# A change to a kernel

A Trainium2 kernel in raw Bass. Each change is traced through the code before it is run; then its result is given, and at the end why.

## The inputs

From the reference program:

~~~python
kernel_name = 'mk_perceiver_d1_seqx_r8_2c7224'
~~~

The reference program's inputs, by name, type and shape:

~~~text
x: float32 [64, 64, 128]
ctx_1024: float32 [64, 128, 128]
mask_Bx1x1xS2_ik0: int32 [64, 1, 1, 128]
L0_xattn_Wq: float32 [128, 128]
L0_xattn_bq: float32 [128]
L0_xattn_Wk: float32 [128, 128]
L0_xattn_bk: float32 [128]
L0_xattn_Wv: float32 [128, 128]
L0_xattn_bv: float32 [128]
L0_xattn_Wo: float32 [128, 128]
L0_xattn_bo: float32 [128]
L0_attn_Wq: float32 [128, 512]
L0_attn_Wk: float32 [128, 512]
L0_attn_Wv: float32 [128, 128]
L0_attn_Wg: float32 [128, 128]
L0_attn_Wgk1: float32 [128, 16]
L0_attn_Wgk2: float32 [16, 512]
L0_attn_bgk2: float32 [512]
L0_attn_Wo: float32 [128, 128]
L0_attn_gnw: float32 [32]
L0_ffn_router_w: float32 [128, 8]
L0_ffn_router_b: float32 [8]
L0_ffn_w1: float32 [8, 128, 1024]
L0_ffn_w2: float32 [8, 512, 128]
~~~

## The kernel

This version passes the check below. Parts that the changes do not touch are left out, as marked.

~~~python
from contextlib import ExitStack
import concourse.bass as bass
from concourse import mybir
F32 = mybir.dt.float32
BF16 = mybir.dt.bfloat16
I32 = mybir.dt.int32
ALU = mybir.AluOpType
ACT = mybir.ActivationFunctionType
AX = mybir.AxisListType
P = 128
B, SQ, D = 64, 64, 128
SK = 128
# ... lines 13 to 16 left out
NT = B * SQ // P
# ... lines 18 to 20 left out
def cross_attention(nc, rows, xres, ident, wts, slots, later, x, ctx_in, mask, Wq, bq, Wk, bk, Wv, bv, Wo, bo, ident_in, heads_in):
# ... lines 22 to 24 left out
    with ExitStack() as ctx:
        def sb(name, shape, dt=F32):
            return ctx.enter_context(nc.sbuf_tensor(name, shape, dt))
        def psum(name):
            return ctx.enter_context(nc.psum_tensor(name, [P, 512], F32))
# ... lines 30 to 52 left out
        on = sb("on", [P, 2, 64])
# ... lines 54 to 70 left out
        def run(eng, step, tail):
            for i in range(3):
                step(i, i % 2)
            with eng.Fori(3, NT - 3, 2) as i:
                step(i, 1)
                step(i + 1, 0)
            for i in range(NT - 3, NT):
                step(i, i % 2)
            tail(NT)
        def from_(i, k):
            return not isinstance(i, int) or i >= k
        def has(i, k):
            return not isinstance(i, int) or i + k < NT
# ... lines 84 to 104 left out
        def _(pool):
# ... lines 106 to 117 left out
            def power(i, p):
                pool.wait_ge(s["veps_ready"], i + 1)
                nc.gpsimd.tensor_tensor(rstd[:, p:p + 1], veps[:, p:p + 1], halfs[:, :], ALU.pow).then_inc(s["rstd_ready"], 1)
            def prepare(i, p):
# ... lines 122 to 126 left out
                nc.gpsimd.tensor_tensor(xres[:, bass.ds(i, 1), :], xres[:, bass.ds(i, 1), :],
                                        bor[:, :].rearrange("p (n d) -> p n d", n=1), ALU.add).then_inc(s["residual_ready"], 1)
# ... lines 129 to 155 left out
        def _(act):
# ... lines 157 to 172 left out
            def evacuate(i, u):
# ... lines 174 to 177 left out
                nc.scalar.activation(pts[:, u, :], PT[u % 2][:, :], ACT.Copy).then_inc(s["pt_out"], 1)
            def turned_out(i, p):
                act.wait_ge(s["turned"], i + 1)
                if from_(i, 2):
                    act.wait_ge(s["q_ready"], i - 1)
                nc.scalar.activation(xt[:, p, :], TB[:, 0:384], ACT.Copy).then_inc(s["turned_out"], 1)
# ... lines 184 to 188 left out
            def q_out(i, p):
                act.wait_ge(s["q_ready"], i + 1)
# ... lines 191 to 193 left out
            def ot_out(i):
                act.wait_ge(s["ot_ready"], i + 1)
                if from_(i, 1):
                    act.wait_ge(s["y_ready"], i)
                nc.scalar.activation(ot[:, :, :, :], KO[0:64, 256:512].rearrange("p (b t q) -> p t b q", b=2, t=2),
                                     ACT.Copy).then_inc(s["ot_out"], 1)
            def step(i, p):
# ... lines 201 to 205 left out
                if has(i, 1):
                    turned_out(i + 1, 1 - p)
                exp(i, 1)
                if has(i, 1):
# ... lines 210 to 212 left out
                if has(i, 1):
# ... lines 214 to 218 left out
            def tail(i):
                evacuate(i - 1, 2)
                ot_out(i - 2)
                evacuate(i - 1, 3)
                ot_out(i - 1)
            turned_out(0, 0)
            k_out(0, 0)
            q_out(0, 0)
            run(act, step, tail)
        @block.vector
        def _(dve):
# ... lines 230 to 245 left out
            def aggregate(i, p):
                nc.vector.bn_aggr(aggr[:, p, :], stats[:, p, :]).then_inc(s["aggr_ready"], 1)
                dve.wait_ge(s["aggr_ready"], i + 1)
                nc.vector.tensor_scalar(veps[:, p:p + 1], aggr[:, p, 1:2], EPS, None, ALU.add).then_inc(s["veps_ready"], 1)
            def scale(i, p):
                dve.wait_ge(s["rstd_ready"], i + 1)
                if from_(i, 2):
                    dve.wait_ge(s["turned"], i - 1)
                nc.vector.tensor_scalar(xn[:, p, :].rearrange("p (n d) -> p n d", n=1), xres[:, bass.ds(i, 1), :],
                                        aggr[:, p, 0:1], rstd[:, p:p + 1], ALU.subtract, ALU.mult).then_inc(s["xn_ready"], 1)
            def kv_out(i, p):
# ... lines 257 to 259 left out
                for b in range(2):
                    nc.vector.tensor_tensor(vx[:, p, b, :, 0:16],
                                            VY[:, P * b:P * b + P].rearrange("p (j w) -> p j w", j=8),
                                            bvr[:, :].rearrange("p (j w) -> p j w", j=8), ALU.add).then_inc(s["kv_out"], 1)
            def divide(i):
                dve.wait_ge(s["pv_ready"], NU * (i + 1))
                if from_(i, 1):
                    dve.wait_ge(s["ot_ready"], i)
                nc.vector.reciprocal(rc[:, :].rearrange("p (b j a) -> p b j a", b=2, j=8), o_ps[:, :, :, 16:17]).then_inc(s["rc_ready"], 1)
                dve.wait_ge(s["rc_ready"], i + 1)
                for t in range(2):
                    r = slice(64 * t, 64 * t + 64)
                    nc.vector.tensor_tensor(on[r, :, :].rearrange("p b (j d) -> p b j d", j=8), o_ps[r, :, :, 8 * t:8 * t + 8],
                                            rc[r, :].rearrange("p (b j a) -> p b j a", b=2, j=8).broadcast_to([64, 2, 8, 8]),
                                            ALU.mult).then_inc(s["on_ready"], 1)
            def add(i):
                dve.wait_ge(s["y_ready"], i + 1)
                dve.wait_ge(s["residual_ready"], i + 1)
                nc.vector.tensor_tensor(xres[:, bass.ds(i, 1), :], VY[:, 256:384].rearrange("p (n d) -> p n d", n=1),
                                        xres[:, bass.ds(i, 1), :], ALU.add).then_inc(s["x1_ready"], 1)
            def step(i, p):
                unit(i, 0)
                unit(i, 1)
                if from_(i, 2):
                    add(i - 2)
                if has(i, 2):
                    norm(i + 2, p)
                unit(i, 2)
                if has(i, 2):
# ... lines 289 to 291 left out
                if has(i, 1):
                    kv_out(i + 1, 1 - p)
                if has(i, 2):
                    scale(i + 2, p)
                unit(i, 3)
            def tail(i):
                add(i - 2)
                divide(i - 1)
                add(i - 1)
            dve.wait_ge(const_in, 16 * NCONST)
            dve.wait_ge(ones_set, 4)
            for i in range(2):
                norm(i, i)
                aggregate(i, i)
                scale(i, i)
            kv_out(0, 0)
            run(dve, step, tail)
        @block.tensor
        def _(pe):
# ... lines 311 to 328 left out
            def turn_prob(i, u):
# ... lines 330 to 333 left out
                for c in range(4):
                    last = nc.tensor.transpose(PT[u % 2][:, c * P:c * P + P], prob[:, u, c * P:c * P + P], ident[:, :])
                last.then_inc(s["pt_ready"], 1)
            def values(i, u, p):
# ... lines 338 to 341 left out
                if u == 0 and from_(i, 1):
                    pe.wait_ge(s["on_ready"], 2 * i)
# ... lines 344 to 348 left out
            def turn(i, p):
                pe.wait_ge(s["xn_ready"], i + 1)
                pe.wait_ge(tile_in[p], 48 * (half(i, p) + 1))
                if from_(i, 1):
                    pe.wait_ge(s["q_out"], i)
                for b in range(2):
                    nc.tensor.transpose(TB[:, b * P:b * P + P], cin[:, p, b, :], ident[:, :])
                nc.tensor.transpose(TB[:, 256:384], xn[:, p, :], ident[:, :]).then_inc(s["turned"], 1)
            def keys_values(i, p):
                pe.wait_ge(s["turned_out"], i + 1)
# ... lines 359 to 369 left out
            def queries(i, p):
                pe.wait_ge(s["turned_out"], i + 1)
                nc.tensor.matmul(TB[:, 384:512], wq[:, :], xt[:, p, 256:384], start=True, stop=True).then_inc(s["q_ready"], 1)
            def output_divided(i):
                pe.wait_ge(s["on_ready"], 2 * (i + 1))
                pe.wait_ge(s["k_out"], (i + 3) if has(i, 2) else NT)
            def turn_output(i):
                for b in range(2):
                    last = nc.tensor.transpose(KO[0:64, 256 + b * P:384 + b * P], on[:, b, :], ident[:, :])
                last.then_inc(s["ot_ready"], 1)
            def project(i):
                pe.wait_ge(s["ot_out"], i + 1)
                pe.wait_ge(s["kv_out"], 2 * (i + 3) if has(i, 2) else 2 * NT)
                for t in range(2):
                    last = nc.tensor.matmul(VY[:, 256:384], ot[:, t, :, :].rearrange("p b q -> p (b q)"), wo2[:, t, :],
                                            start=(t == 0), stop=(t == 1))
                last.then_inc(s["y_ready"], 1)
            def step(i, p):
# ... lines 388 to 395 left out
                if has(i, 1):
                    turn(i + 1, 1 - p)
                logits(i, 1, p)
                if has(i, 1):
                    queries(i + 1, 1 - p)
                if from_(i, 2):
                    project(i - 2)
# ... lines 403 to 405 left out
                if has(i, 1):
# ... lines 407 to 414 left out
            def tail(i):
# ... lines 416 to 421 left out
                project(i - 2)
# ... lines 423 to 425 left out
                project(i - 1)
            pe.wait_ge(const_in, 16 * NCONST)
            pe.wait_ge(ones_set, 4)
            turn(0, 0)
            keys_values(0, 0)
            queries(0, 0)
            run(pe, step, tail)
def linear_attention(nc, xres, ident, wts):
    HG, DK, DV, LR = 4, 128, 32, 16
    NB = B * SQ // 512
    T4 = 512 // P
    with ExitStack() as ctx:
        def sb(name, shape, dt=F32):
            return ctx.enter_context(nc.sbuf_tensor(name, shape, dt))
        def psum(name):
            return ctx.enter_context(nc.psum_tensor(name, [P, 512], F32))
        def sem(name):
            return ctx.enter_context(nc.semaphore(name))
        xt = sb("g_xt", [D, NB, 512])
        xs = sb("g_xs", [D, 512])
        low = sb("g_low", [LR + 1, NB, 512])
        val = sb("g_val", [P, NB, T4, P])
        silu = sb("g_silu", [P, NB, 512])
# ... lines 449 to 452 left out
        neg, mag = (sb("g_" + n, [P, 2, 512]) for n in ("neg", "mag"))
        cum, grow, decay = (sb("g_" + n, [P, 2, 512]) for n in ("cum", "grow", "decay"))
        qg, ki, am = (sb("g_" + n, [P, 2, 512]) for n in ("qg", "ki", "am"))
        gneg, gmag = sb("g_gneg", [P, 512]), sb("g_gmag", [P, 512])
# ... lines 457 to 482 stand in the diff
            return t[:, bass.ds(c, 1), :].rearrange("p a n -> p (a n)")
        @block.gpsimd
        def _(pool):
            nc.gpsimd.memset(halfs[:, :], -0.5).then_inc(s["set_up"], 1)
            nc.gpsimd.memset(low[:, :, :], 1.0).then_inc(s["set_up"], 1)
# ... lines 488 to 491 left out
            def keep(c):
                pool.wait_ge(s["turned_out"], c + 1)
                nc.gpsimd.tensor_copy(cols(xt, c), xs[:, :]).then_inc(s["x_kept"], 1)
            def power(c):
                pool.wait_ge(s["veps_ready"], c + 1)
                nc.gpsimd.tensor_tensor(rstd[:, :], veps[:, :], halfs[:, 0:T4], ALU.pow).then_inc(s["rstd_ready"], 1)
            def total(n, par):
                pool.wait_ge(s["log_ready"], n + 1)
                nc.gpsimd.tensor_tensor(neg[:, par, :], neg[:, par, :], mag[:, par, :], ALU.add).then_inc(s["tot_ready"], 1)
            def gate_total(c):
                pool.wait_ge(s["glog_ready"], c + 1)
                nc.gpsimd.tensor_tensor(gneg[:, :], gneg[:, :], gmag[:, :], ALU.add).then_inc(s["gsum_ready"], 1)
            def rms_power(c):
                pool.wait_ge(s["meps_ready"], c + 1)
# ... lines 506 to 531 stand in the diff
                act.wait_ge(s["turned"], c + 1)
                if from_(c, 1):
                    act.wait_ge(s["v_ready"], c)
                    act.wait_ge(s["x_kept"], c)
                nc.scalar.activation(xs[:, :], T[:, :], ACT.Copy).then_inc(s["turned_out"], 1)
            def low_out(c):
                act.wait_ge(s["low_ready"], c + 1)
                nc.scalar.activation(low[0:LR, bass.ds(c, 1), :].rearrange("p a n -> p (a n)"), T[0:LR, :], ACT.Copy).then_inc(s["low_out"], 1)
            def v_out(c):
                act.wait_ge(s["v_ready"], c + 1)
                nc.scalar.activation(val[:, bass.ds(c, 1), :, :].rearrange("p a t n -> p (a t n)"), V[:, :], ACT.Copy).then_inc(s["v_out"], 1)
            def front(n, par):
# ... lines 544 to 551 stand in the diff
                nc.scalar.activation(mag[:, par, :], mag[:, par, :], ACT.Ln, bias=1.0).then_inc(s["log_ready"], 1)
            def back(n, par):
                act.wait_ge(s["cum_ready"], n + 1)
                if not isinstance(n, int) or n >= 2:
                    act.wait_ge(s["ki_ready"], n - 1)
                nc.scalar.activation(decay[:, par, :], cum[:, par, :], ACT.Exp, scale=-1.0 / 16).then_inc(s["decay_ready"], 1)
                nc.scalar.activation(grow[:, par, :], cum[:, par, :], ACT.Exp, scale=1.0 / 16).then_inc(s["grow_ready"], 1)
            def gate_front(c):
                act.wait_ge(s["gate_ready"], c + 1)
                if from_(c, 1):
                    act.wait_ge(s["silu_ready"], c)
                nc.scalar.activation(gneg[:, :], T[:, :], ACT.Relu, scale=-1.0)
                nc.scalar.activation(gmag[:, :], T[:, :], ACT.Abs).then_inc(s["gmag_ready"], 1)
                act.wait_ge(s["gmag_ready"], c + 1)
                nc.scalar.activation(gmag[:, :], gmag[:, :], ACT.Exp, scale=-1.0).then_inc(s["gexp_ready"], 1)
                act.wait_ge(s["gexp_ready"], c + 1)
                nc.scalar.activation(gmag[:, :], gmag[:, :], ACT.Ln, bias=1.0).then_inc(s["glog_ready"], 1)
# ... lines 569 to 609 stand in the diff
                for t in range(T4):
                    last = nc.vector.bn_stats(stats[:, t, :], xres[:, bass.ds(c * T4 + t, 1), :].rearrange("p n d -> p (n d)"))
                last.then_inc(s["stats_ready"], 1)
                dve.wait_ge(s["stats_ready"], c + 1)
            def aggregate(c):
# ... lines 615 to 618 left out
                nc.vector.tensor_scalar(veps[:, :], aggr[:, :, 1], EPS, None, ALU.add).then_inc(s["veps_ready"], 1)
            def unit(n, par, c):
                dve.wait_ge(s["decay_ready"], n + 1)
                dve.wait_ge(s["q_ready"], n + 1)
                if not isinstance(n, int) or n >= 2:
                    dve.wait_ge(s["a_ready"], n - 1)
                nc.vector.scalar_tensor_tensor(out=qg[:, par, :], in0=Q[:, :], scalar=DK ** -0.5, in1=decay[:, par, :],
# ... lines 626 to 641 stand in the diff
                                          A[:, :].rearrange("p (t i) -> p t i", t=T4)).then_inc(s["am_ready"], 1)
            def make_silu(c):
                dve.wait_ge(s["gsig_ready"], c + 1)
                nc.vector.tensor_tensor(cols(silu, c), T[:, :], gneg[:, :], ALU.mult).then_inc(s["silu_ready"], 1)
            def mean_square(c):
                dve.wait_ge(s["sq_ready"], c + 1)
                nc.vector.tensor_reduce(ms[:, :], sq[:, :].rearrange("p (a v) -> p a v", v=DV), AX.X, ALU.add).then_inc(s["ms_ready"], 1)
                dve.wait_ge(s["ms_ready"], c + 1)
# ... lines 650 to 658 stand in the diff
                dve.wait_ge(s["ot_ready"], c + 1)
# ... lines 660 to 666 stand in the diff
                xb = xres[:, bass.ds(c * T4, T4), :]
                nc.vector.tensor_tensor(xb, V[:, :].rearrange("p (t n) -> p t n", t=T4), xb, ALU.add).then_inc(s["x2_ready"], 1)
            def scale(c):
                dve.wait_ge(s["rstd_ready"], c + 1)
                if from_(c, 1):
                    dve.wait_ge(s["turned"], c)
                for t in range(T4):
                    last = nc.vector.tensor_scalar(xn[:, t:t + 1, :], xres[:, bass.ds(c * T4 + t, 1), :],
                                                   aggr[:, t, 0:1], rstd[:, t:t + 1], ALU.subtract, ALU.mult)
                last.then_inc(s["xn_ready"], 1)
# ... lines 677 to 708 stand in the diff
                gate(c - 1)
                add(c - 1)
            dve.wait_ge(s["set_up"], NSET)
            dve.wait_ge(wts["loaded"], wts["nload"])
            for c in range(2):
                norm(c)
                aggregate(c)
                scale(c)
            make_silu(0)
            scan(0, 0)
            run(dve, step, tail)
        @block.tensor
# ... lines 721 to 729 stand in the diff
                last.then_inc(s["turned"], 1)
            def gate_low_rank(c):
                pe.wait_ge(s["turned_out"], c + 1)
                nc.tensor.matmul(T[0:LR, :], wts["wgk1"][:, :], xs[:, :], start=True, stop=True).then_inc(s["low_ready"], 1)
# ... lines 734 to 759 stand in the diff
                pe.wait_ge(s["ki_ready"], n + 1)
                if not isinstance(n, int) or n >= 1:
                    pe.wait_ge(s["am_ready"], n)
                for t in range(T4):
                    r = slice(t * P, t * P + P)
                    last = nc.tensor.matmul(A[:, r], ki[:, par, r], qg[:, par, r], start=True, stop=True)
                last.then_inc(s["a_ready"], 1)
# ... lines 767 to 773 stand in the diff
                                            start=True, stop=True)
# ... lines 775 to 790 stand in the diff
                last.then_inc(s["y_ready"], 1)
# ... lines 792 to 817 stand in the diff
                products(HG * c - 1, 1)
                outputs(HG * c - 2, 0, c - 1, 2)
                project(c - 2)
                outputs(HG * c - 1, 1, c - 1, 3)
                turn_output(c - 1)
                project(c - 1)
            pe.wait_ge(s["set_up"], NSET)
# ... lines 825 to 834 stand in the diff
    NS = (B * SQ + NE * (P - 1)) // P
    FC = F // P
    DEEP = 6
    NB, T4 = NT // 4, 4
    out_rows = out.rearrange("b s d -> (b s) d")
    slot_rows = slots.rearrange("(n p) w -> n p w", p=P)
    with ExitStack() as ctx:
        def sb(name, shape, dt=F32):
            return ctx.enter_context(nc.sbuf_tensor(name, shape, dt))
        def psum(name):
            return ctx.enter_context(nc.psum_tensor(name, [P, 512], F32))
# ... lines 846 to 864 left out
        XT, AT, Y, LG = psum("eXT"), psum("eAT"), psum("eY"), psum("eLG")
        HA, HG = [psum("eHA0"), psum("eHA1")], [psum("eHG0"), psum("eHG1")]
        s = {n: sem("e_" + n) for n in (
            "set_up", "stats_ready", "aggr_ready", "veps_ready", "rstd_ready", "xn_ready", "turned", "turned_out",
            "logits_ready", "route", "exp_ready", "ranks_ready", "chain", "sorted", "scattered", "rest_in", "who_ready",
            "sx_turned", "sx_out", "h_ready", "silu_ready", "act_ready", "at_ready", "at_out", "y_ready", "fin_ready",
# ... lines 871 to 873 left out
        def run(eng, step, tail):
            for j in range(DEEP):
                step(j, j, 0)
            with eng.Fori(1, (NS - 1) // DEEP, 1) as r:
                for b in range(DEEP):
                    step(r * DEEP + b, b, r)
            for j in range(NS - (NS - 1) % DEEP - 1, NS):
                step(j, j % DEEP, j // DEEP)
            tail(NS)
        def from_(j, k):
            return j >= k if isinstance(j, int) else True
        def has(j, k):
            return j + k < NS if isinstance(j, int) else True
        @block.sync
        def _(sp):
# ... lines 889 to 893 left out
            run(sp, load, lambda j: None)
        @block.gpsimd
        def _(pool):
# ... lines 897 to 899 left out
            for c in range(NB):
# ... lines 901 to 921 left out
            run(pool, store, all_stored)
        @block.scalar
        def _(act):
            for c in range(NB):
# ... lines 926 to 928 left out
                nc.scalar.activation(xt[:, :], XT[:, :], ACT.Copy).then_inc(s["turned_out"], 1)
# ... lines 930 to 932 left out
            def turned_out(j, p):
                act.wait_ge(s["sx_turned"], j + 1)
                if from_(j, 2):
                    act.wait_ge(s["h_ready"], j - 1)
                nc.scalar.activation(sxt[:, p, :], XT[:, 0:P], ACT.Copy).then_inc(s["sx_out"], 1)
            def silu(j, p):
# ... lines 939 to 941 left out
                nc.scalar.activation(act_a[:, p, :], HA[p][:, :], ACT.Silu).then_inc(s["silu_ready"], 1)
            def at_out(j, p):
# ... lines 944 to 946 left out
                nc.scalar.activation(act_t[:, p, :, :], AT[:, :].rearrange("p (c k) -> p c k", c=FC), ACT.Copy).then_inc(s["at_out"], 1)
            def step(j, b, r):
                p = b % 2
                if has(j, 1):
                    turned_out(j + 1, 1 - p)
                if from_(j, 1):
                    at_out(j - 1, 1 - p)
                silu(j, p)
            turned_out(0, 0)
            run(act, step, lambda j: at_out(j - 1, (NS - 1) % 2))
        @block.vector
        def _(dve):
            for c in range(NB):
# ... lines 960 to 967 left out
                nc.vector.tensor_scalar(veps[:, :], aggr[:, :, 1], EPS, None, ALU.add).then_inc(s["veps_ready"], 1)
# ... lines 969 to 980 left out
            dve.wait_ge(s["logits_ready"], NB)
            then(nc.vector.tensor_tensor(lg[:, :, :], LG[:, 0:NT * NE].rearrange("p (t e) -> p t e", e=NE),
                                         over(wts["rb"][:, :].rearrange("p (a e) -> p a e", a=1), [P, NT, NE]), ALU.add))
# ... lines 984 to 995 left out
            then(nc.vector.tensor_reduce(ssum[:, :], ex[:, :, :], AX.X, ALU.add))
# ... lines 997 to 999 left out
            then(nc.vector.tensor_tensor_scan(inc[:, :, :].rearrange("p e t -> p (e t)"), wts["again"][:, :],
                                              cnt[:, :, :].rearrange("p e t -> p (e t)"), 0.0, ALU.mult, ALU.add))
            then(nc.vector.tensor_scalar(numi[:, :], inc[:, :, NT - 1], float(P - 1), None, ALU.add))
            then(nc.vector.tensor_scalar(numi[:, :], numi[:, :], 7, None, ALU.arith_shift_right))
            then(nc.vector.tensor_copy(num[:, :], numi[:, :]))
            then(nc.vector.tensor_tensor_scan(ends[:, :], ones[:, :], num[:, :], 0.0, ALU.mult, ALU.add))
            then(nc.vector.tensor_tensor(base[:, :], ends[:, :], num[:, :], ALU.subtract))
            then(nc.vector.tensor_tensor(start[:, :, :].rearrange("p t e -> p e t"), inc[:, :, :], cnt[:, :, :], ALU.subtract))
            then(nc.vector.scalar_tensor_tensor(out=start[:, :, :], in0=over(base[:, :].rearrange("p (a e) -> p a e", a=1), [P, NT, NE]),
                                                scalar=float(P), in1=start[:, :, :], op0=ALU.mult, op1=ALU.add))
            then(nc.vector.tensor_tensor(start[:, :, :], LG[:, 0:256].rearrange("p (t e) -> p t e", e=NE), start[:, :, :], ALU.add))
            then(nc.vector.tensor_tensor(start[:, :, :], start[:, :, :], hot[:, :, :], ALU.mult))
            then(nc.vector.tensor_reduce(pos[:, :], start[:, :, :], AX.X, ALU.add))
# ... lines 1013 to 1015 left out
            then(nc.vector.tensor_reduce(who[:, :], below[:, :, :], AX.X, ALU.add))
            nc.vector.tensor_scalar(whoi[:, :], who[:, :], float(NE - 1), None, ALU.min).then_inc(s["who_ready"], 1)
            def gate(j, p):
                dve.wait_ge(s["silu_ready"], j + 1)
                if from_(j, 2):
                    dve.wait_ge(s["at_ready"], j - 1)
                nc.vector.tensor_tensor(act_h[:, p, :], HG[p][:, :], act_a[:, p, :], ALU.mult).then_inc(s["act_ready"], 1)
            def finish(j, b, r):
# ... lines 1024 to 1027 left out
                nc.vector.scalar_tensor_tensor(out=fin[:, b, :], in0=Y[:, 0:D], scalar=sx[:, b, 2 * D + 1:2 * D + 2],
                                               in1=sx[:, b, D:2 * D], op0=ALU.mult, op1=ALU.add).then_inc(s["fin_ready"], 1)
            def step(j, b, r):
                if from_(j, 2):
                    finish(j - 2, (b - 2) % DEEP, r if b >= 2 else r - 1)
                gate(j, b % 2)
            def tail(j):
                finish(j - 2, (NS - 2) % DEEP, (NS - 2) // DEEP)
                finish(j - 1, (NS - 1) % DEEP, (NS - 1) // DEEP)
            run(dve, step, tail)
        @block.tensor
        def _(pe):
            for c in range(NB + 1):
                if c < NB:
                    pe.wait_ge(s["xn_ready"], c + 1)
                    if c:
                        pe.wait_ge(s["turned_out"], c)
                    for t in range(T4):
                        last = nc.tensor.transpose(XT[:, t * P:t * P + P], rows[:, c * T4 + t, 0:D], ident[:, :])
                    last.then_inc(s["turned"], 1)
                if c < NB:
                    pe.wait_ge(s["turned_out"], c + 1)
# ... lines 1050 to 1054 left out
            nc.tensor.matmul(LG[:, 0:256], wts["before"][:, :], hot[:, :, :].rearrange("p t e -> p (t e)"), start=True, stop=True)
# ... lines 1056 to 1058 left out
            def turn(j, b, r):
                pe.wait_ge(sx_in[b], 16 * (r + 1))
                if from_(j, 1):
                    pe.wait_ge(s["sx_out"], j)
                nc.tensor.transpose(XT[:, 0:P], sx[:, b, 0:D], ident[:, :]).then_inc(s["sx_turned"], 1)
            def up(j, p):
# ... lines 1065 to 1070 left out
                nc.tensor.matmul(HG[p][:, :], sxt[:, p, :], wts["w1"][:, bass.ds(e, 1), F:2 * F].rearrange("p a f -> p (a f)"),
                                 start=True, stop=True).then_inc(s["h_ready"], 1)
            def turn_act(j, p):
# ... lines 1074 to 1076 left out
                for f in range(FC):
                    last = nc.tensor.transpose(AT[:, f * P:f * P + P], act_h[:, p, f * P:f * P + P], ident[:, :])
# ... lines 1079 to 1088 left out
            def step(j, b, r):
                p = b % 2
                if has(j, 1):
                    turn(j + 1, (b + 1) % DEEP, r if b < DEEP - 1 else r + 1)
                up(j, p)
                if from_(j, 1):
                    turn_act(j - 1, 1 - p)
                if from_(j, 2):
                    down(j - 2, p)
            def tail(j):
                down(j - 2, (NS - 2) % 2)
                turn_act(j - 1, (NS - 1) % 2)
                down(j - 1, (NS - 1) % 2)
            turn(0, 0, 0)
            run(pe, step, tail)
def layer(nc, t, out):
# ... lines 1105 to 1107 left out
    with ExitStack() as ctx:
# ... lines 1109 to 1112 left out
        ident = sb("ident", [P, P])
        wts = {"wq": sb("a_wq", [D, 512]), "wk": sb("a_wk", [D, 512]), "wv": sb("a_wv", [D, P]), "wg": sb("a_wg", [D, P]),
               "wo": sb("a_wo", [P, D]), "wgk1": sb("a_wgk1", [D, 16]), "wgk2": sb("a_wgk2", [17, 512]), "gnw": sb("a_gnw", [P, 1]),
               "causal": sb("causal", [P, P], I32), "w1": sb("w1", [D, NE, 2 * F]), "w2": sb("w2", [P, NE, F // P, D]),
               "rw": sb("rw", [D, NE]), "rb": sb("rb", [P, NE]), "order": sb("order", [P, NE]), "again": sb("again", [P, NE * NT]),
               "before": sb("before", [P, P]), "all": sb("all", [P, P]), "tiles": sb("tiles", [P, NS]),
               "token": sb("token", [P, NT], I32)}
        later = [(wts[k][:, :], t["L0_attn_" + n]) for k, n in (("wq", "Wq"), ("wk", "Wk"), ("wv", "Wv"), ("wg", "Wg"), ("wo", "Wo"), ("wgk1", "Wgk1"))]
        later += [(wts["wgk2"][0:16, :], t["L0_attn_Wgk2"]), (wts["wgk2"][16:17, :], t["L0_attn_bgk2"].rearrange("(a n) -> a n", a=1))]
        later += [(wts["gnw"][32 * h:32 * h + 32, :], t["L0_attn_gnw"].rearrange("(p a) -> p a", a=1)) for h in range(4)]
# ... lines 1123 to 1130 left out
        cross_attention(nc, rows, xres, ident, wts, slots, later, t["x"], t["ctx_1024"], t["mask_Bx1x1xS2_ik0"],
                        *(t["L0_xattn_" + n] for n in ("Wq", "bq", "Wk", "bk", "Wv", "bv", "Wo", "bo")), t["ident"], t["heads"])
        linear_attention(nc, xres, ident, wts)
        experts(nc, rows, xres, ident, wts, slots, out)
# ... lines 1135 to 1159 left out
~~~

## The check

Each version is built for the chip and then run in the instruction-level simulator with its race detector on. The run must end, and the outputs must be finite and agree with the reference within bounds. A version can fail by a data race, a semaphore race, a deadlock, NaN or inf, wrong values, a read of memory that it has not written, or a refusal by the build. The simulator fills memory that was never written with NaN and refuses most reads of bytes that still belong to an earlier tile. The race detector takes semaphore waits and drains, with what follows from them, as order. Queue order serves between TensorE's matmuls and transposes, except in the row-tile case below; on another engine it does not order a compute instruction's write after an earlier compute instruction's read, whatever the distance. It also counts as data races, when nothing orders them, two engines on one PSUM bank and 32-partition quadrant, reads included; two matmuls from different row tiles of one tiling mode into one bank and quadrant; and two Pool instructions in which different Q7 cores both read or both write the same 16 partitions, the cores being counted from each operand's start partition. A wait on an engine's compute instruction covers its earlier compute instructions. Most reads of SBUF or PSUM bytes last written under another tensor's name are refused, padding included.

## Change 1, to the kernel above

~~~diff
--- before.py
+++ after.py
@@ -457,26 +457,25 @@
         sq, on, og = sb("g_sq", [P, 512]), sb("g_on", [P, 512]), sb("g_og", [P, 512])
         ms, meps, rms = sb("g_ms", [P, 16]), sb("g_meps", [P, 16]), sb("g_rms", [P, 16])
         halfs = sb("g_halfs", [P, 16])
-        Z = [psum("gZ0"), psum("gZ1")]
-        Q, K, A, O, T, V = (psum("g" + n) for n in "QKAOTV")
+        Z, Q, K, A, O, T, U, V = (psum("g" + n) for n in "ZQKAOTUV")
         s = {n: sem("g_" + n) for n in (
             "set_up", "x_kept", "stats_ready", "aggr_ready", "veps_ready", "rstd_ready", "xn_ready", "turned", "turned_out", "low_ready",
             "low_out", "v_ready", "v_out", "gate_ready", "gmag_ready", "gexp_ready", "glog_ready", "gsum_ready", "gsig_ready",
             "silu_ready", "z_ready", "mag_ready", "exp_ready", "log_ready", "tot_ready", "cum_ready", "grow_ready",
-            "decay_ready", "q_ready", "k_ready", "qg_ready", "ki_ready", "a_ready", "am_ready", "o_ready", "sq_ready",
+            "decay_ready", "q_ready", "k_ready", "qg_ready", "ki_ready", "a_ready", "am_ready", "o_ready", "o_out", "sq_ready",
             "ms_ready", "meps_ready", "rms_ready", "on_ready", "ot_ready", "og_ready", "y_ready", "x2_ready")}
         NSET = 7
         block = ctx.enter_context(nc.Block())
         def run(eng, step, tail):
-            step(0)
-            step(1)
-            with eng.Fori(2, NB - 2, 1) as c:
+            for c in range(3):
+                step(c)
+            with eng.Fori(3, NB - 2, 1) as c:
                 step(c)
             step(NB - 2)
             step(NB - 1)
             tail(NB)
         def from_(c, k):
-            return c >= k if isinstance(c, int) else k <= 2
+            return c >= k if isinstance(c, int) else k <= 3
         def has(c, k):
             return c + k < NB if isinstance(c, int) else k <= 2
         def cols(t, c):
@@ -506,26 +505,23 @@
                 nc.gpsimd.tensor_tensor(rms[:, :], meps[:, :], halfs[:, :], ALU.pow).then_inc(s["rms_ready"], 1)
             def step(c):
                 for h in range(HG):
-                    if h < 2 or has(c, 1):
-                        total(HG * c + h + 2, h % 2)
+                    if h == 3 and from_(c, 1):
+                        rms_power(c - 1)
+                    if h == 0 or has(c, 1):
+                        total(HG * c + h + 3, (h + 1) % 2)
                     if h == 0 and has(c, 1):
                         keep(c + 1)
                     if h == 1 and has(c, 2):
                         power(c + 2)
-                    if h == 2:
-                        if from_(c, 1):
-                            rms_power(c - 1)
-                        if has(c, 1):
-                            gate_total(c + 1)
-            def tail(c):
-                rms_power(c - 1)
+                    if h == 2 and has(c, 1):
+                        gate_total(c + 1)
             power(0)
             keep(0)
             gate_total(0)
-            total(0, 0)
-            total(1, 1)
+            for n in range(3):
+                total(n, n % 2)
             power(1)
-            run(pool, step, tail)
+            run(pool, step, lambda c: rms_power(c - 1))
         @block.scalar
         def _(act):
             def turned_out(c):
@@ -544,8 +540,8 @@
                 act.wait_ge(s["z_ready"], n + 1)
                 if not isinstance(n, int) or n >= 2:
                     act.wait_ge(s["cum_ready"], n - 1)
-                nc.scalar.activation(neg[:, par, :], Z[par][:, :], ACT.Relu, scale=-1.0)
-                nc.scalar.activation(mag[:, par, :], Z[par][:, :], ACT.Abs).then_inc(s["mag_ready"], 1)
+                nc.scalar.activation(neg[:, par, :], Z[:, :], ACT.Relu, scale=-1.0)
+                nc.scalar.activation(mag[:, par, :], Z[:, :], ACT.Abs).then_inc(s["mag_ready"], 1)
                 act.wait_ge(s["mag_ready"], n + 1)
                 nc.scalar.activation(mag[:, par, :], mag[:, par, :], ACT.Exp, scale=-1.0).then_inc(s["exp_ready"], 1)
                 act.wait_ge(s["exp_ready"], n + 1)
@@ -569,41 +565,43 @@
             def gate_sigmoid(c):
                 act.wait_ge(s["gsum_ready"], c + 1)
                 nc.scalar.activation(gneg[:, :], gneg[:, :], ACT.Exp, scale=-1.0).then_inc(s["gsig_ready"], 1)
-            def square(c):
+            def o_out(c):
                 act.wait_ge(s["o_ready"], HG * (c + 1))
                 if from_(c, 1):
+                    act.wait_ge(s["ot_ready"], c)
                     act.wait_ge(s["ms_ready"], c)
-                nc.scalar.activation(sq[:, :], O[:, :], ACT.Square).then_inc(s["sq_ready"], 1)
+                nc.scalar.activation(on[:, :], O[:, :], ACT.Copy).then_inc(s["o_out"], 1)
+                act.wait_ge(s["o_out"], c + 1)
+                nc.scalar.activation(sq[:, :], on[:, :], ACT.Square).then_inc(s["sq_ready"], 1)
             def step(c):
                 for h in range(HG):
                     n = HG * c + h
-                    if h < 2 or has(c, 1):
-                        front(n + 2, h % 2)
-                    if h == 1 and from_(c, 1):
-                        square(c - 1)
+                    if h == 1 and has(c, 1):
+                        low_out(c + 1)
+                    if h == 3 and has(c, 1):
+                        v_out(c + 1)
                     if h < 3 or has(c, 1):
                         back(n + 1, (h + 1) % 2)
-                    if has(c, 1):
-                        if h == 0:
-                            turned_out(c + 1)
-                        if h == 1:
-                            low_out(c + 1)
-                        if h == 2:
-                            gate_front(c + 1)
-                        if h == 3:
-                            v_out(c + 1)
-                            gate_sigmoid(c + 1)
-            def tail(c):
-                square(c - 1)
+                    if h == 0 and has(c, 1):
+                        turned_out(c + 1)
+                    if h == 2 and from_(c, 1):
+                        o_out(c - 1)
+                    if h == 0 or has(c, 1):
+                        front(n + 3, (h + 1) % 2)
+                    if h == 2 and has(c, 1):
+                        gate_front(c + 1)
+                    if h == 3 and has(c, 1):
+                        gate_sigmoid(c + 1)
             turned_out(0)
             low_out(0)
+            front(0, 0)
             gate_front(0)
             v_out(0)
             gate_sigmoid(0)
-            front(0, 0)
             front(1, 1)
             back(0, 0)
-            run(act, step, tail)
+            front(2, 0)
+            run(act, step, lambda c: o_out(c - 1))
         @block.vector
         def _(dve):
             def norm(c):
@@ -626,16 +624,16 @@
                                                op0=ALU.mult, op1=ALU.mult).then_inc(s["qg_ready"], 1)
                 dve.wait_ge(s["grow_ready"], n + 1)
                 dve.wait_ge(s["k_ready"], n + 1)
+                if not isinstance(n, int) or n >= 1:
+                    dve.wait_ge(s["a_ready"], n)
+                if not isinstance(n, int) or n >= 3:
+                    dve.wait_ge(s["o_ready"], n - 2)
                 nc.vector.tensor_tensor(ki[:, par, :], K[:, :], grow[:, par, :], ALU.mult).then_inc(s["ki_ready"], 1)
             def scan(n, par):
                 dve.wait_ge(s["tot_ready"], n + 1)
                 if not isinstance(n, int) or n >= 2:
                     dve.wait_ge(s["grow_ready"], n - 1)
                 nc.vector.tensor_tensor_scan(cum[:, par, :], reset[:, :], neg[:, par, :], 0.0, ALU.mult, ALU.add).then_inc(s["cum_ready"], 1)
-            def mask_waits(n):
-                dve.wait_ge(s["a_ready"], n + 1)
-                if not isinstance(n, int) or n >= 2:
-                    dve.wait_ge(s["o_ready"], n - 1)
             def mask(n, par):
                 nc.vector.copy_predicated(am[:, par, :].rearrange("p (t i) -> p t i", t=T4),
                                           wts["causal"][:, :].rearrange("p (a i) -> p a i", a=1).broadcast_to([P, T4, P]),
@@ -650,9 +648,7 @@
                 nc.vector.tensor_scalar(meps[:, :], ms[:, :], 1.0 / DV, EPS, ALU.mult, ALU.add).then_inc(s["meps_ready"], 1)
             def over_rms(c):
                 dve.wait_ge(s["rms_ready"], c + 1)
-                if from_(c, 1):
-                    dve.wait_ge(s["ot_ready"], c)
-                nc.vector.tensor_tensor(on[:, :].rearrange("p (a v) -> p a v", v=DV), O[:, :].rearrange("p (a v) -> p a v", v=DV),
+                nc.vector.tensor_tensor(on[:, :].rearrange("p (a v) -> p a v", v=DV), on[:, :].rearrange("p (a v) -> p a v", v=DV),
                                         rms[:, :].rearrange("p (a b) -> p a b", b=1).broadcast_to([P, 16, DV]),
                                         ALU.mult).then_inc(s["on_ready"], 1)
             def gate(c):
@@ -660,7 +656,7 @@
                 dve.wait_ge(s["silu_ready"], c + 1)
                 if from_(c, 1):
                     dve.wait_ge(s["y_ready"], c)
-                nc.vector.scalar_tensor_tensor(out=og[:, :], in0=T[:, :], scalar=wts["gnw"][:, :], in1=cols(silu, c),
+                nc.vector.scalar_tensor_tensor(out=og[:, :], in0=U[:, :], scalar=wts["gnw"][:, :], in1=cols(silu, c),
                                                op0=ALU.mult, op1=ALU.mult).then_inc(s["og_ready"], 1)
             def add(c):
                 dve.wait_ge(s["y_ready"], c + 1)
@@ -677,32 +673,34 @@
             def step(c):
                 for h in range(HG):
                     n = HG * c + h
+                    if h < 3 or has(c, 1):
+                        scan(n + 1, (h + 1) % 2)
                     unit(n, h % 2, c)
                     if h > 0 or from_(c, 1):
-                        mask_waits(n - 1)
-                    if h < 3 or has(c, 1):
-                        scan(n + 1, (h + 1) % 2)
-                    if h > 0 or from_(c, 1):
                         mask(n - 1, (h + 1) % 2)
-                    if h == 1 and from_(c, 2):
-                        add(c - 2)
-                    if h == 2 and from_(c, 1):
-                        mean_square(c - 1)
-                        over_rms(c - 1)
-                    if h == 3:
-                        if has(c, 1):
-                            make_silu(c + 1)
-                        if from_(c, 1):
-                            gate(c - 1)
+                    if h == 0 and from_(c, 2):
+                        gate(c - 2)
                     if h == 0 and has(c, 2):
                         norm(c + 2)
                     if h == 1 and has(c, 2):
                         aggregate(c + 2)
-                    if h == 2 and has(c, 2):
-                        scale(c + 2)
+                    if h == 2:
+                        if has(c, 2):
+                            scale(c + 2)
+                        if from_(c, 1):
+                            mean_square(c - 1)
+                    if h == 3:
+                        if from_(c, 1):
+                            over_rms(c - 1)
+                        if has(c, 1):
+                            make_silu(c + 1)
+                        if from_(c, 2):
+                            add(c - 2)
             def tail(c):
-                mask_waits(HG * c - 1)
+                dve.wait_ge(s["a_ready"], HG * c)
+                dve.wait_ge(s["o_ready"], HG * c - 2)
                 mask(HG * c - 1, 1)
+                gate(c - 2)
                 add(c - 2)
                 mean_square(c - 1)
                 over_rms(c - 1)
@@ -721,9 +719,7 @@
         def _(pe):
             def turn(c):
                 pe.wait_ge(s["xn_ready"], c + 1)
-                if from_(c, 3) or not isinstance(c, int):
-                    pe.wait_ge(s["og_ready"], c - 2)
-                elif from_(c, 1):
+                if from_(c, 1):
                     pe.wait_ge(s["silu_ready"], c)
                 for t in range(T4):
                     last = nc.tensor.transpose(T[:, t * P:t * P + P], xn[:, t, :], ident[:, :])
@@ -734,26 +730,27 @@
             def gate_values(c):
                 pe.wait_ge(s["low_out"], c + 1)
                 nc.tensor.matmul(T[:, :], wts["wg"][:, :], xs[:, :], start=True, stop=True).then_inc(s["gate_ready"], 1)
-                if from_(c, 3) or not isinstance(c, int):
-                    pe.wait_ge(s["x2_ready"], c - 2)
-                elif from_(c, 1):
+                if from_(c, 4) or not isinstance(c, int):
+                    pe.wait_ge(s["x2_ready"], c - 3)
+                if from_(c, 1):
                     pe.wait_ge(s["v_out"], c)
                 for t in range(T4):
                     last = nc.tensor.matmul(V[:, t * P:t * P + P], xs[:, t * P:t * P + P], wts["wv"][:, :], start=True, stop=True)
                 last.then_inc(s["v_ready"], 1)
-            def log_gates(n, par, c, h):
-                nc.tensor.matmul(Z[par][:, :], wts["wgk2"][:, h * P:h * P + P], cols(low, c), start=True, stop=True).then_inc(s["z_ready"], 1)
-            def queries_keys(n, c, h):
+            def log_gates(c, h):
+                nc.tensor.matmul(Z[:, :], wts["wgk2"][:, h * P:h * P + P], cols(low, c), start=True, stop=True).then_inc(s["z_ready"], 1)
+            def queries(n, c, h):
                 if h == 0:
                     pe.wait_ge(s["x_kept"], c + 1)
                 if not isinstance(n, int) or n >= 1:
                     pe.wait_ge(s["qg_ready"], n)
                 nc.tensor.matmul(Q[:, :], wts["wq"][:, h * P:h * P + P], cols(xt, c), start=True, stop=True).then_inc(s["q_ready"], 1)
+            def keys(n, c, h):
                 if not isinstance(n, int) or n >= 1:
                     pe.wait_ge(s["ki_ready"], n)
-                if h < 2 or has(c, 1):
-                    pe.wait_ge(s["mag_ready"], n + 1)
-                    if h == 2:
+                if h == 0 or has(c, 1):
+                    pe.wait_ge(s["mag_ready"], n + 3)
+                    if h == 1:
                         pe.wait_ge(s["low_out"], c + 2)
                 nc.tensor.matmul(K[:, :], wts["wk"][:, h * P:h * P + P], cols(xt, c), start=True, stop=True).then_inc(s["k_ready"], 1)
             def products(n, par):
@@ -767,7 +764,7 @@
             def outputs(n, par, c, h):
                 pe.wait_ge(s["am_ready"], n + 1)
                 if h == 0 and from_(c, 1):
-                    pe.wait_ge(s["on_ready"], c)
+                    pe.wait_ge(s["o_out"], c)
                 for t in range(T4):
                     last = nc.tensor.matmul(O[:, t * P + h * DV:t * P + h * DV + DV], am[:, par, t * P:t * P + P],
                                             val[:, bass.ds(c, 1), t, h * DV:h * DV + DV].rearrange("p a v -> p (a v)"),
@@ -775,16 +772,15 @@
                 last.then_inc(s["o_ready"], 1)
             def turn_output(c):
                 pe.wait_ge(s["on_ready"], c + 1)
-                pe.wait_ge(s["silu_ready"], c + 3 if has(c, 2) else NB)
-                if isinstance(c, int) and c == NB - 1:
+                if from_(c, 1):
                     pe.wait_ge(s["og_ready"], c)
                 for t in range(T4):
-                    last = nc.tensor.transpose(T[:, t * P:t * P + P], on[:, t * P:t * P + P], ident[:, :])
+                    last = nc.tensor.transpose(U[:, t * P:t * P + P], on[:, t * P:t * P + P], ident[:, :])
                 last.then_inc(s["ot_ready"], 1)
             def project(c):
                 pe.wait_ge(s["og_ready"], c + 1)
-                pe.wait_ge(s["v_out"], c + 3 if has(c, 2) else NB)
-                if isinstance(c, int) and c == NB - 1:
+                pe.wait_ge(s["v_out"], c + 4 if has(c, 3) else NB)
+                if isinstance(c, int) and c >= NB - 2:
                     pe.wait_ge(s["x2_ready"], c)
                 for t in range(T4):
                     last = nc.tensor.matmul(V[:, t * P:t * P + P], og[:, t * P:t * P + P], wts["wo"][:, :], start=True, stop=True)
@@ -792,26 +788,26 @@
             def step(c):
                 for h in range(HG):
                     n = HG * c + h
-                    queries_keys(n, c, h)
-                    if h < 2:
-                        log_gates(n + 2, h % 2, c, h + 2)
-                    elif has(c, 1):
-                        log_gates(n + 2, h % 2, c + 1, h - 2)
+                    queries(n, c, h)
                     if h > 0 or from_(c, 1):
                         products(n - 1, (h + 1) % 2)
+                    if h == 0 and has(c, 1):
+                        turn(c + 1)
+                    keys(n, c, h)
+                    if h == 0:
+                        log_gates(c, 3)
+                    elif has(c, 1):
+                        log_gates(c + 1, h - 1)
                     if h > 1:
                         outputs(n - 2, h % 2, c, h - 2)
                     elif from_(c, 1):
                         outputs(n - 2, h % 2, c - 1, h + 2)
-                    if h == 0:
-                        if from_(c, 2):
-                            project(c - 2)
-                        if has(c, 1):
-                            turn(c + 1)
+                    if h == 0 and has(c, 1):
+                        gate_low_rank(c + 1)
                     if h == 1 and has(c, 1):
-                        gate_low_rank(c + 1)
-                    if h == 2 and has(c, 1):
                         gate_values(c + 1)
+                    if h == 3 and from_(c, 2):
+                        project(c - 2)
                     if h == 3 and from_(c, 1):
                         turn_output(c - 1)
             def tail(c):
@@ -825,10 +821,13 @@
             pe.wait_ge(wts["loaded"], wts["nload"])
             turn(0)
             gate_low_rank(0)
+            pe.wait_ge(s["low_out"], 1)
+            log_gates(0, 0)
             gate_values(0)
-            pe.wait_ge(s["low_out"], 1)
-            log_gates(0, 0, 0, 0)
-            log_gates(1, 1, 0, 1)
+            pe.wait_ge(s["mag_ready"], 1)
+            log_gates(0, 1)
+            pe.wait_ge(s["mag_ready"], 2)
+            log_gates(0, 2)
             run(pe, step, tail)
 def experts(nc, rows, xres, ident, wts, slots, out):
     NE, F = 8, 512
~~~

### Trace

1. The diff in order, with NB = 64·64/512 = 8, HG = 4, units n = 0..31.
 - PSUM names: two Z banks become one, and U is new. The semaphore o_out is new.
 - `run`: steps 0, 1, 2 are unrolled, then Fori(3, 6), then 6 and 7. `from_` on a loop value accepts k <= 3. `has` stays at k <= 2 for a loop value.
 - Pool: `total` runs three units ahead, and rms_power moves to h == 3.
 - ACT: front reads the single Z. `square` becomes o_out (O to `on`, then `on` to sq). The step order changes.
 - DVE: the waits of mask_waits move into unit. over_rms works in place on `on`. gate reads U. gate and add move.
 - PE: the waits of turn, gate_values, turn_output and project change. queries and keys are split, turn_output writes U, and log_gates runs three ahead.

2. Space. The names "ZQKAOTUV" give eight tiles of [P, 512] fp32, one 2 KiB bank each. The Trainium skill's PSUM page gives 8 banks per partition. The old form was 2 + 6 = 8 too, so the bank count closes.

3. Can the one Z bank be overwritten while ACT reads it? `log_gates` for unit n+3 follows `pe.wait_ge(s["mag_ready"], n + 3)` in keys(n). That count is reached when front(n+2) has read Z with Abs, and its Relu is earlier on ACT. In the prologue log_gates(0, 1) waits for mag 1 and log_gates(0, 2) for mag 2. At n = 0 log_gates(0, 3) waits for mag 3, which front(2, 0) supplies. At n = 1 the wait is mag 4, from front(3) in ACT step 0, h = 0. Every write of Z is ordered after the read before it.

4. Does the early part of the split make a circle? At n = 2 keys waits for mag 5, that is front(4), issued on ACT at h = 1. Its Z comes from PE at n = 1, after low_out 2. low_out(1) stands first at ACT h = 1 and needs gate_low_rank(1), issued by PE at n = 0. front(4) needs cum 3, the scan of unit 2, which DVE issues at h = 1 before unit(1). No circle here.

5. mask_waits is gone: what orders A and am? unit(n) now waits `a_ready, n` and `o_ready, n - 2` before ki, and mask(n-1) follows it. a_ready n covers products(n-1), and PE issues that before keys(n), so k_ready does not block it. mask(n-1) overwrites am of unit n-3, read by outputs(n-3), whose count is n-2. The tail waits 32 and 30 for mask(31). At n = 3 the o_ready target is 1, from outputs(0) at PE step n = 2. Closed.

6. O and `on`. o_out(c) waits `o_ready, HG * (c + 1)`, and for c >= 1 ot_ready c and ms_ready c. The Copy writes `on`, the o_out wait orders the Square behind it, and over_rms writes `on` only after rms_ready, which descends from sq_ready. outputs at h == 0 of chunk c waits `o_out, c` before it writes O again. The Square's read of `on` is therefore finished before the in-place write.

7. T and U. turn(c) waits `silu_ready, c`. make_silu(c-1) is the last reader of T, since gsig_ready puts it after the ACT reads of gate_front. U is written by turn_output(c) after og_ready c, which is gate(c-1), its only reader. og is rewritten after y_ready c. These close.

8. V in the unrolled steps. gate_values(1..3) waits v_out 1, 2, 3. No project precedes them, because the first is project(0) at step 2, h == 3. It evaluates `c + 4 if has(c, 3) else NB` with the int 0: 0 + 3 < 8, so the target is v_out 4. PE issued gate_values(3) at step 2, h = 1, so ACT reaches v_out(3) at h = 3 and the count is 4. This trip passes, and add(0) raises x2_ready to 1 afterwards.

9. V in the Fori, c = 3. gate_values(4) at h = 1 takes `from_(c, 4) or not isinstance(c, int)`, true by its second half, and waits x2_ready c-3 with the argument c+1 = 4, so 1. That is met by add(0). It also waits v_out 4, which is met. The count then reaches v_ready 5.

10. At h == 3 of that trip, is the target of project(c - 2) still c + 4? Its argument is a loop expression, not an int. `has(c, 3)` returns `k <= 2`, and 3 <= 2 is False. The conditional is decided in Python as the instruction is built, so the wait becomes `v_out >= NB`, that is 8. The value intended at this trip is 5. The previous form asked has(c, 2), which is true for a loop value. Unlike `from_`, which the diff raised to 3, `has` was left at 2.

11. Who can raise v_out to 8? v_out(c) runs once per chunk after `v_ready, c + 1`. Eight increments need v_ready 8, hence gate_values(7), which PE issues at step 6, h == 1. PE stands at step 3, h == 3, where it has issued gate_values(0) to (4) only. v_ready is 5, so v_out stops at 5. PE's instruction stream is in order past a wait, so turn_output(2), step 4 and everything after never issue.

12. Could anything else release it? v_out has a single incrementer, the ACT copy of V. ACT goes on into step 4 and then starves for new PE results, as do DVE and Pool. No printed line decrements or clears v_out. The integer calls at steps 6 and 7 and in the tail are correct: project(4) has 4 + 3 < 8 and waits 8 when gate_values(7) is already issued. They are never reached.

13. Weighing. Z, A/am, O/on, T/U and V show no race up to the third chunk, and no NaN source: U is written by turn_output before gate reads it, behind ot_ready. The certain fault on every schedule is the v_out >= 8 wait in the first Fori trip. The forecast is a hang with PE waiting on v_out, whose value remains 5.

Verdict before the run: it deadlocks (chance of passing: 3 in 100).

### Result

The version deadlocked.

~~~text
DeadlockException: Deadlock detected!
simulate(): machine quiescent with 19 timeline(s) still parked — deadlock:
  core 0 I-1906: parked on SemWait { wait: SyncWait { sync_type: semaphore, id: 157, ant_name: Some("g_log_ready"), wait_mode: sem_ge_imm, wait_value: Some(3), wait_reg: None }, receive_overhead_ns: 35 }
  core 0 I-2052: parked on SemWait { wait: SyncWait { sync_type: semaphore, id: 159, ant_name: Some("g_cum_ready"), wait_mode: sem_ge_imm, wait_value: Some(1), wait_reg: None }, receive_overhead_ns: 8 }
[cut]
~~~

## Trying a fix

The printed part of the message, which is cut, parks one wait at `g_log_ready` 3 and one at `g_cum_ready` 1. The first is `total(2, 0)` in the Pool prologue, the second `back(0, 0)` on ACT. `front(2, 0)`, which raises log_ready to 3, stands behind `back(0, 0)`. cum_ready 1 needs `scan(0, 0)`, which DVE reaches after `scale(1)`; that waits for rstd_ready 2, hence `power(1)`. The lengthened loop `for n in range(3):` puts `total(2, 0)` before `power(1)` and closes the circle. One repair is to issue `power(1)` before `total(2, 0)`; veps_ready 2 needs none of the totals, and moving it keeps the third unit of lead. Steps 10 and 11 of the trace hold for a later fault, the `v_out` target in `project`, so that is mended there too.

~~~diff
--- before.py
+++ after.py
@@ -519,7 +519,7 @@
             keep(0)
             gate_total(0)
+            power(1)
             for n in range(3):
                 total(n, n % 2)
-            power(1)
             run(pool, step, lambda c: rms_power(c - 1))
         @block.scalar
@@ -780,5 +780,5 @@
             def project(c):
                 pe.wait_ge(s["og_ready"], c + 1)
-                pe.wait_ge(s["v_out"], c + 4 if has(c, 3) else NB)
+                pe.wait_ge(s["v_out"], c + 4 if has(c, 3) or not isinstance(c, int) else NB)
                 if isinstance(c, int) and c >= NB - 2:
                     pe.wait_ge(s["x2_ready"], c)
~~~

`power(1)` now needs none of the totals, and its wait for veps_ready 2 also covers the read of `rstd` by `scale(0)`. DVE then reaches `scan(0, 0)`, and ACT reaches `front(2, 0)`. In the loop, `project(c - 2)` waits for c + 2, reached after `gate_values(c + 1)`; at c = 3 to 5 this stays below NB. Recounting the four streams found no further circle, and og_ready 6 covers `add(4)` before `project(5)`. The remaining risk is a fault in left-out lines. Chance of passing: 88 in 100.

The patched version passed the check.

The pass confirms that the patched version's prologue and loop run to the end. The patch cures both circles. The hunk on `power(1)` was never run without the hunk on `v_out`, so no run proves the latter needed, and the patched version was not run on a chip. Totals 0 and 1 now stand behind veps_ready 2, an order the passing kernel did not have. Placing `power(1)` between `total(1, 1)` and `total(2, 0)` would avoid that. The third unit of lead stays.

## Why change 1 failed

The rule is in the code: a queue does not pass its own unmet wait, so no wait may stand ahead of an increment that its own chain needs. In the passing kernel `power(1)` followed only totals 0 and 1, and both fronts preceded `back(0, 0)`.

The second fault has its own rule: a helper that Python evaluates while the kernel is built must answer for the loop value at every distance asked of it, or the call must cover the loop value itself, as with `or not isinstance(c, int)`. The old `project` asked `has(c, 2)`, which is true there.

A chip would hang too (not run): the waits are unsatisfiable, which the Trainium skill's page on debugging hangs lists as a usual cause.

The trace in hindsight. The outcome was forecast from a wrong first cause. Steps 10 and 11 hold on a real second fault, the `v_out` 8 wait, which the failing run never reached; the patched version lacks it. False or incomplete steps:
- Step 3, "mag 3, which front(2, 0) supplies", names the right instruction, and its order for Z holds, but it does not ask whether `front(2, 0)` can issue. It cannot, and mag_ready stays 2.
- Steps 8 and 9, "This trip passes" and "The count then reaches v_ready 5": the counts are right only once the prologue completes, as it does in the patched version. In the failing run neither trip is reached.
- Step 11, "PE stands at step 3, h == 3" and "v_ready is 5": in the run PE stops in step 0 at `turn(1)`, lacking xn_ready 2; v_ready is 1.
- Step 12, "ACT goes on into step 4": ACT stops in its prologue.
- Step 13, "certain fault on every schedule": the prologue circle comes first. Its forecast of PE waiting on v_out at 5 is false too: PE waits on xn_ready, and v_out is 1.

No step followed Pool's prologue. That the `v_out` 8 wait alone would hang follows from the code; it was not run.

To carry over. When a software pipeline is made one unit deeper, walk every engine's prologue queue together, and check that no added or moved wait stands ahead of an increment its own chain needs. Also evaluate helpers such as `has` for the loop value at each new distance.
